# A change to a kernel

A Trainium2 kernel in raw Bass. Each change is traced through the code before it is run; then its result is given, and at the end why.

## The inputs

The reference program's inputs, by name, type and shape:

~~~text
x: float32 [16, 256, 512]
cond_2048: float32 [16, 512]
pos_BxS: int32 [16, 256]
mask_1x1xSxS_ff0: float32 [1, 1, 256, 256]
L0_cond_Wqkv: float32 [1536, 512]
L0_cond_q_bias: float32 [512]
L0_cond_v_bias: float32 [512]
L0_cond_scale_mul_log: float32 [1, 16, 1, 1]
L0_cond_Wproj: float32 [512, 512]
L0_cond_bproj: float32 [512]
L0_cond_Wada: float32 [3072, 512]
L0_cond_bada: float32 [3072]
L0_cond_Wfc1: float32 [2048, 512]
L0_cond_bfc1: float32 [2048]
L0_cond_Wfc2: float32 [512, 2048]
L0_cond_bfc2: float32 [512]
L1_cond_ln1_w: float32 [512]
L1_cond_ln1_tw: float32 [512, 512]
L1_cond_ln2_w: float32 [512]
L1_cond_ln2_tw: float32 [512, 512]
L1_cond_Wq: float32 [512, 512]
L1_cond_Wk: float32 [64, 512]
L1_cond_Wv: float32 [64, 512]
L1_cond_Wo: float32 [512, 512]
L1_cond_Wg: float32 [2048, 512]
L1_cond_Wu: float32 [2048, 512]
L1_cond_Wd: float32 [512, 2048]
~~~

## The kernel

This version passes the check below. Parts that the changes do not touch are left out, as marked.

~~~python
from contextlib import ExitStack, contextmanager
import numpy as np
import concourse.bass as bass
from concourse import mybir
F32 = mybir.dt.float32
F32R = mybir.dt.float32r
I32 = mybir.dt.int32
ACT = mybir.ActivationFunctionType
ALU = mybir.AluOpType
AX = mybir.AxisListType.X
P = 128
B, L, C = 16, 256, 512
CC = C // P
# ... lines 14 to 16 left out
HID = 4 * C
# ... lines 18 to 25 left out
def semaphores(nc, prefix):
    made = []
    def sem(name):
        made.append(nc.alloc_semaphore(name=f"{prefix}_{name}"))
        return made[-1]
    yield sem
    nc.clear_and_free_semaphores(made)
    nc.all_engine_barrier()
class At:
    def __init__(self, half, par):
        self.half, self.par = half + par // 2 if par // 2 else half, par % 2
    def __add__(self, k):
        return At(self.half, self.par + k)
    def __sub__(self, k):
        return At(self.half - 4, self.par + 8 - k)
    def count(self, per, k):
        return self.half * (2 * per) + (self.par * per + k)
    def value(self):
        return self.half * 2 + self.par
    def first(self):
        return isinstance(self.half, int) and self.value() == 0
    def live(self, n=B):
        return not isinstance(self.half, int) or 0 <= self.value() < n
# ... lines 49 to 54 left out
def split_products(eng, out, stat, mov, first, last):
    eng.matmul(out, stat[0], mov[0], start=first, stop=False)
    eng.matmul(out, stat[0], mov[1], start=False, stop=False)
    return eng.matmul(out, stat[1], mov[0], start=False, stop=last)
class ChunkWeights:
    def __init__(self, sem, name, tiles, drams, order):
        self.tiles, self.drams, self.order = tiles, drams, order
        self.loaded = [sem(f"{name}_loaded{n}") for n in range(len(order))]
        self.high_ready, self.low_ready = sem(f"{name}_high"), sem(f"{name}_low")
    def columns(self, n):
        key, first, last = self.order[n]
        w = self.tiles[key].width
        return self.tiles[key], slice(first * w, last * w), self.drams[key]
    def load(self, eng, n):
        tile, cols, dram = self.columns(n)
        eng.dma_start(tile.raw[:, cols], dram[:, cols]).then_inc(self.loaded[n], 16)
# ... lines 71 to 74 left out
    def rest(self, dve, n):
        tile, cols, _ = self.columns(n)
        dve.wait_ge(self.high_ready, n + 1)
        dve.tensor_tensor(tile.low[:, cols], tile.raw[:, cols], tile.high[:, cols].bitcast(F32), ALU.subtract).then_inc(self.low_ready, 1)
    def piece(self, key, chunk):
        return next(n for n, (k, first, last) in enumerate(self.order) if k == key and first <= chunk < last)
    def wait_for(self, eng, key, chunk):
        eng.wait_ge(self.low_ready, self.piece(key, chunk) + 1)
def aligned(nc):
    return -(-nc.sbuf_base // 32) * 32
class SplitTile:
    def __init__(self, nc, ctx, name, chunks, width, at=None, low_at=None):
# ... lines 87 to 90 left out
        if at is None:
            at = aligned(nc)
            ctx.enter_context(nc.sbuf_tensor(name + "_place", [P, 2 * chunks * width], F32))
# ... lines 94 to 96 left out
    def parts(self, pattern, **sizes):
        return [t[:, :].rearrange(pattern, **sizes) for t in (self.high, self.low)]
class DenseInput:
    TT, T, NJ = 2 * TB, 2 * L, HID // P
    SIZE = 4 * 9 * C * 2
    def __init__(self, nc, ctx, io, mods):
        self.small = {n: ctx.enter_context(nc.sbuf_tensor(f"m0_{n}", [P, w], F32)) for n, w in
# ... lines 104 to 107 left out
    def place(self, nc, sem, io, at):
        def tile(name, shape, dt=F32):
            nonlocal at
            t = nc.alloc_sbuf_tensor_at("m0_" + name, shape, dt, offset=at)
            at += 4 * int(np.prod(shape[1:]))
            return t
        self.xin = tile("xin", [P, self.TT, C])
        self.xn = tile("xn", [P, self.TT, C])
        self.h32 = tile("h32", [P, 2, self.T])
        self.hh = tile("hh", [P, CC, self.T], F32R)
        self.hl = tile("hl", [P, CC, self.T], F32R)
        self.up = SplitTile(nc, None, "m0_up", self.NJ, C, at)
        self.end = at + 8 * self.NJ * C
        self.x_loaded = [sem(f"x_loaded{i}") for i in range(self.TT)]
        self.b1_loaded, self.half_ready = sem("b1_loaded"), sem("half")
        self.stats_ready, self.mean_ready, self.var_ready, self.rstd_ready, self.xn_ready = [
            sem(n) for n in ("stats", "mean", "var", "rstd", "xn")]
        self.hT_ready, self.h32_ready, self.hh_ready, self.hl_ready = sem("hT"), sem("h32"), sem("hh"), sem("hl")
        order = [("up", 0, 1), ("up", 1, 2), ("up", 2, 4), ("down", 0, 1), ("down", 1, 2), ("up", 4, 6), ("down", 2, 4), ("up", 6, 8),
                 ("down", 4, 6), ("up", 8, 11), ("down", 6, 8), ("up", 11, 14), ("down", 8, 11), ("up", 14, 16), ("down", 11, 14),
                 ("down", 14, 16)]
        self.weights = ChunkWeights(sem, "w", {"up": self.up}, {"up": io["Wfc1T"], "down": io["Wfc2T"]}, order)
    def load(self, sp, x, b, t):
        wait(sp, self.xn_ready, (b - 1).count(self.TT, t + 1))
        sp.dma_start(self.xin[:, t, :], x[bass.ds((b.value() * self.TT + t) * P, P), :]).then_inc(self.x_loaded[t], 16)
# ... lines 133 to 138 left out
        TT = self.TT
# ... lines 140 to 154 left out
    def transposes(self, pe, ps, ident, b, c):
        if c == 0:
            pe.wait_ge(self.xn_ready, b.count(self.TT, self.TT))
        wait(pe, self.h32_ready, b.count(CC, c - 1))
# ... lines 159 to 161 left out
    def modulate(self, act, ps, b, c):
        act.wait_ge(self.hT_ready, b.count(CC, c + 1))
        wait(act, self.hl_ready, b.count(CC, c - 1))
# ... lines 165 to 167 left out
        ins.then_inc(self.h32_ready, 1)
    def high(self, act, b, c):
        act.wait_ge(self.h32_ready, b.count(CC, c + 1))
        act.activation(self.hh[:, c, :], self.h32[:, c % 2, :], ACT.Copy).then_inc(self.hh_ready, 1)
    def low(self, dve, b, c):
        dve.wait_ge(self.hh_ready, b.count(CC, c + 1))
        dve.tensor_tensor(self.hl[:, c, :], self.h32[:, c % 2, :], self.hh[:, c, :].bitcast(F32), ALU.subtract).then_inc(self.hl_ready, 1)
class AttentionInput:
    NQ = C + 2 * D1
    NA = NQ // 2
    def __init__(self, nc, ctx, mods):
        self.stats, self.mv, self.square, self.var, self.rstd, self.spacer, self.minus_half = [
            ctx.enter_context(nc.sbuf_tensor(f"a1_{n}", [P, w], F32)) for n, w in
            (("stats", 6), ("mv", 2), ("square", 1), ("var", TB), ("rstd", TB), ("spacer", 1), ("minus_half", 1))]
        self.mod = mods["mod1"][0]
    def place(self, nc, sem, io, at):
        def tile(name, shape, dt=F32):
            nonlocal at
            t = nc.alloc_sbuf_tensor_at("a1_" + name, shape, dt, offset=at)
            at += 4 * int(np.prod(shape[1:]))
            return t
        self.qkv = SplitTile(nc, None, "a1_qkv", 2 * CC, self.NA, at)
        at += 16 * CC * self.NA
        self.xin = tile("xin", [P, 2, TB, C])
        self.xn = tile("xn", [P, TB, C])
        self.h32 = tile("h32", [P, CC, L])
        self.hh = tile("hh", [P, CC, L], F32R)
        self.hl = tile("hl", [P, CC, L], F32R)
        self.end = at
        self.half_ready = sem("half")
        self.x_loaded = [sem(f"x_loaded{i}") for i in range(2)]
        self.stats_ready, self.mean_ready, self.square_ready, self.var_ready = sem("stats"), sem("mean"), sem("square"), sem("var")
        self.rstd_ready, self.xn_ready = sem("rstd"), sem("xn")
        self.hT_ready, self.h32_ready, self.hh_ready, self.hl_ready = sem("hT"), sem("h32"), sem("hh"), sem("hl")
        order = [("qkv", 0, 2), ("qkv", 2, 4), ("qkv", 4, 6), ("qkv", 6, 8), ("out", 0, 2), ("out", 2, 4)]
        self.weights = ChunkWeights(sem, "w", {"qkv": self.qkv}, {"qkv": io["Wqkv1T"], "out": io["WoT"]}, order)
    def load(self, sp, x, b, row=None):
        wait(sp, self.xn_ready, (b - 2).count(TB, TB))
        row = b.value() if row is None else row
        sp.dma_start(self.xin[:, b.par, :, :], x[bass.ds(row * L, L), :].rearrange("(t p) c -> p t c", p=P))\
            .then_inc(self.x_loaded[b.par], 16)
# ... lines 209 to 234 left out
    def modulate(self, act, ps, b, pair):
        wait(act, self.hl_ready, (b - 1).count(2, 2))
        act.wait_ge(self.hT_ready, b.count(2, pair + 1))
        for i in range(2):
            c = 2 * pair + i
            dst, scale = (self.h32[:, c, :], self.mod[:, b.value(), c:c + 1]) if b.live() else self.gated.row(b, c)
            act.activation(dst, ps[:, i * L:(i + 1) * L], ACT.Copy, scale=scale).then_inc(self.h32_ready, 1)
    def high(self, act, b, pair):
        act.wait_ge(self.h32_ready, b.count(CC, 2 * pair + 2))
        h32, hh, _ = self.rows(b, pair)
        act.activation(hh, h32, ACT.Copy).then_inc(self.hh_ready, 1)
    def low(self, dve, b, pair):
        dve.wait_ge(self.hh_ready, b.count(2, pair + 1))
        h32, hh, hl = self.rows(b, pair)
        dve.tensor_tensor(hl, h32, hh.bitcast(F32), ALU.subtract).then_inc(self.hl_ready, 1)
    def rows(self, b, pair):
        two = slice(2 * pair, 2 * pair + 2)
        if b.live():
            return self.h32[:, two, :], self.hh[:, two, :], self.hl[:, two, :]
        return self.gated.rows(b, two)
class GatedInput:
    KB = 1024
    PLACES = {"gate": (0, 16 * KB), "up": (32 * KB, 76 * KB), "down": (48 * KB, 92 * KB),
              "uh": 64 * KB, "gate32": 72 * KB, "xres": 108 * KB, "y": 116 * KB, "u32": 124 * KB, "ul": 128 * KB}
# ... lines 259 to 266 stand in the diff
        at = base + -(-(aligned(nc) - base) // 2048) * 2048
        T = 2 * L
        def tile(name, shape, dt=F32):
            nonlocal at
            t = nc.alloc_sbuf_tensor_at("m1_" + name, shape, dt, offset=at)
            at += 4 * int(np.prod(shape[1:]))
            return t
        self.start = at
        self.xin = tile("xin", [P, 2 * TB, C])
        self.xn = tile("xn", [P, 2 * TB, C])
        self.h32 = tile("h32", [P, CC, T])
        self.hh = tile("hh", [P, 2, CC, T], F32R)
        self.hl = tile("hl", [P, 2, CC, T], F32R)
        self.end = at
    def row(self, b, c):
        i = b.value() - B
        return self.h32[:, c, i * L:(i + 1) * L], self.mod[:, i, c:c + 1]
    def rows(self, b, two):
        of = slice((b.value() - B) * L, (b.value() - B + 1) * L)
        return self.h32[:, two, of], self.hh[:, 0, two, of], self.hl[:, 0, two, of]
def attention_l0(nc, io, scratch, mods, dense):
    with ExitStack() as ctx:
        def sb(name, shape, dt=F32):
            return ctx.enter_context(nc.sbuf_tensor("a0_" + name, shape, dt))
        def pb(name, shape):
            return ctx.enter_context(nc.psum_tensor("a0_" + name, shape, F32))
        sem = ctx.enter_context(semaphores(nc, "a0"))
        G = 4
        NG = H0 // G
# ... lines 296 to 299 left out
        hh = sb("hh", [P, CC, L], F32R)
        qk = sb("qk", [P, TB, 2 * C])
        hl = sb("hl", [P, CC, L], F32R)
        square = sb("square", [P, 2 * C])
        wqkv_base = aligned(nc)
        tiles = {"qkv": SplitTile(nc, ctx, "a0_qkv", 3 * CC, C), "proj": SplitTile(nc, ctx, "a0_proj", CC, C)}
# ... lines 306 to 333 left out
        rstd = sb("rstd", [P, TB])
        ss = sb("ss", [P, TB, 2 * H0])
        norm = sb("norm", [P, TB, 2 * H0])
        inv = sb("inv", [P, TB, 2 * H0])
        nmax = sb("nmax", [P, NP, TB])
        psF = [pb(f"psF{i}", [P, C]) for i in range(4)]
        psS = [pb(f"psS{i}", [P, TB, L]) for i in range(G)]
        consts_loaded, const_ready, half_ready = sem("consts_loaded"), sem("const_ready"), sem("half_ready")
        x_loaded = [sem(f"x_loaded{i}") for i in range(2)]
        gamma_loaded = [sem(f"gamma_loaded{i}") for i in range(2)]
        res_loaded = [sem(f"res_loaded{i}") for i in range(TB)]
# ... lines 345 to 347 left out
        hT_ready, h32_ready, hh_ready, hl_ready = sem("hT"), sem("h32"), sem("hh"), sem("hl")
# ... lines 349 to 358 left out
        oTh_ready, oTl_ready = sem("oTh"), sem("oTl")
        proj_ready, y_bias, y_gamma, y_ready = sem("proj"), sem("y_bias"), sem("y_gamma"), sem("y_ready")
        CONSTS = 16 * 5
        order = [("qkv", i, i + 2) for i in range(0, 3 * CC, 2)] + [("proj", 0, 2), ("proj", 2, 4)]
        weights = ChunkWeights(sem, "w", tiles, {"qkv": io["WqkvT"], "proj": io["WprojT"]}, order)
# ... lines 364 to 388 left out
        def place(use):
            return next((i, [n for n, _ in uses].index(use)) for i, uses in enumerate(F_USES) if use in [n for n, _ in uses])
# ... lines 391 to 412 left out
        with nc.Block() as block:
            @block.sync
            def _(sp):
                def load_front(b):
                    wait(sp, xn_ready, (b - 2).count(TB, TB))
                    sp.dma_start(xin[:, b.par, :, :], io["x"][bass.ds(b.value() * L, L), :].rearrange("(t p) c -> p t c", p=P))\
                      .then_inc(x_loaded[b.par], 16)
# ... lines 420 to 428 left out
                def store(b, t):
                    wait(sp, y_ready, b.count(TB, t + 1))
                    sp.dma_start(scratch["x1"][bass.ds(b.value() * L + t * P, P), :], y[:, t, :]).then_inc(stored[t], 16)
# ... lines 432 to 437 left out
                def store_gamma(i, n):
                    sp.wait_ge(feat_ready, i + 1)
                    sp.dma_start(scratch["gamma"][:, n * C:(n + 1) * C], gam[:, :]).then_inc(gam_stored, 16)
# ... lines 441 to 501 left out
            def _(pool):
# ... lines 503 to 533 left out
                def body(b):
# ... lines 535 to 537 left out
                    ahead = (b + 2).live()
# ... lines 539 to 585 left out
            def _(act):
# ... lines 587 to 661 left out
                def body(b):
# ... lines 663 to 665 left out
                    ahead = (b + 2).live()
# ... lines 667 to 743 left out
            def _(pe):
# ... lines 745 to 848 left out
                def body(b):
# ... lines 850 to 852 left out
                    ahead = (b + 2).live()
# ... lines 854 to 965 left out
            def _(dve):
# ... lines 967 to 1143 left out
                def body(b):
# ... lines 1145 to 1147 left out
                    ahead = (b + 2).live()
# ... lines 1149 to 1261 left out
                    if b.value() == B:
                        dense.weights.rest(dve, 0)
                        by_feature(7)
                        dense.weights.rest(dve, 1)
                        dense.weights.rest(dve, 2)
# ... lines 1267 to 1271 left out
                    if ahead:
                        low_h(b + 2, 1)
                over_batches(body, first=0)
def over_blocks(body, first=-2):
    over_batches(body, B // 2, first)
def mlp_l0(nc, io, scratch, mods, dense, sem, attend):
    with ExitStack() as ctx:
        def sb(name, shape, dt=F32):
            return ctx.enter_context(nc.sbuf_tensor("m0_" + name, shape, dt))
        def pb(name, shape):
            return ctx.enter_context(nc.psum_tensor("m0_" + name, shape, F32))
        place = sb("place", [P, (dense.end - aligned(nc)) // 4])
        NJ = HID // P
        TT = 2 * TB
        T = TT * P
        NB = B // 2
        DOWN, ACT_LAG = 3, 1
        weights = dense.weights
        tiles = weights.tiles
        tiles["down"] = SplitTile(nc, ctx, "m0_down", NJ, C)
        W1 = tiles["up"].parts("p (j k n) -> p j k n", j=NJ, k=CC)
        W2 = tiles["down"].parts("p (j n) -> p j n", j=NJ)
        hh, hl, b1 = dense.hh, dense.hl, dense.small["b1"]
# ... lines 1295 to 1297 left out
        ident = sb("ident", [P, P])
        act32 = sb("act32", [P, 2, T])
        uh = sb("uh", [P, 4, T], F32R)
        ul = sb("ul", [P, 4, T], F32R)
        y = sb("y", [P, TT, C])
        psT = [pb(f"psT{i}", [P, T]) for i in range(2)]
        psU = [pb(f"psU{i}", [P, T]) for i in range(2)]
        psD = [pb(f"psD{i}", [P, C]) for i in range(TT)]
        consts_loaded = sem("consts_loaded")
        res_loaded = [sem(f"res_loaded{i}") for i in range(2)]
        stored = [sem(f"stored{i}") for i in range(TT)]
        gamma_loaded = sem("gamma_loaded")
        hT_ready, hl_ready = dense.hT_ready, dense.hl_ready
        up_ready, act_ready, uh_ready, ul_ready, down_ready = sem("up"), sem("act"), sem("uh"), sem("ul"), sem("down")
# ... lines 1312 to 1317 left out
        PIECES_AT = {0: (3, 4, 5), 1: (6, 7), 2: (8, 9), 3: (10, 11), 4: (12, 13), 5: (14, 15)}
# ... lines 1319 to 1326 left out
        with nc.Block() as block:
            @block.sync
            def _(sp):
# ... lines 1330 to 1343 left out
                def store(b, t):
# ... lines 1345 to 1348 left out
                    sp.dma_start(scratch["x2"][bass.ds((b.value() * TT + t) * P, P), :], y[:, t, :]).then_inc(stored[t], 16)
# ... lines 1350 to 1353 left out
                def load_next():
                    sp.wait_ge(dense.xn_ready, NB * TT)
                    sp.wait_ge(dense.hT_ready, NB * CC)
                    sp.wait_ge(dense.hl_ready, NB * CC)
                    for n in range(TAKEN):
                        attend.weights.load(sp, n)
                def load_next_input():
                    sp.wait_ge(up_ready, NB * NJ)
# ... lines 1362 to 1388 left out
            def _(pool):
# ... lines 1390 to 1402 left out
                pool.memset(attend.minus_half[:, :], -0.5).then_inc(attend.half_ready, 1)
                pool.wait_ge(attend.half_ready, 1)
# ... lines 1405 to 1418 left out
            def _(act):
                act.wait_ge(dense.b1_loaded, 16)
                def gelu(b, j):
                    act.wait_ge(up_ready, b.count(NJ, j + 1))
                    wait(act, ul_ready, b.count(NJ, j - 1))
                    act.activation(act32[:, j % 2, :], psU[j % 2][:, :], ACT.Gelu_apprx_tanh, bias=b1[:, j:j + 1]).then_inc(act_ready, 1)
# ... lines 1425 to 1427 left out
                def modulate(b, c):
                    dense.modulate(act, psT[c % 2], b, c)
                    if c == 0:
                        wait(act, up_ready, (b - 1).count(NJ, NJ))
# ... lines 1432 to 1451 left out
            def _(pe):
# ... lines 1453 to 1455 left out
                def up(b, j):
                    if b.first():
                        weights.wait_for(pe, "up", j)
                    wait(pe, act_ready, b.count(NJ, j - 1))
                    for k in range(CC):
                        if j == 0:
                            pe.wait_ge(hl_ready, b.count(CC, k + 1))
                        last = split_products(pe, psU[j % 2][:, :], [w[:, j, k, :] for w in W1],
                                              (hh[:, k, :], hl[:, k, :]), k == 0, k == CC - 1)
                    last.then_inc(up_ready, 1)
# ... lines 1466 to 1500 left out
            def _(dve):
# ... lines 1502 to 1526 left out
                def body(b):
                    for s in range(NJ):
# ... lines 1529 to 1539 left out
                        if b.value() == NB and s == 0:
# ... lines 1541 to 1544 left out
                            for t in range(TB):
                                attend.normalise(dve, At(0, 0), t)
# ... lines 1547 to 1549 left out
                            attend.low(dve, At(0, 0), 0)
                            last_residual(3)
                            attend.low(dve, At(0, 0), 1)
                        pieces(b + 1, s, statistics, STATS_AT)
                        pieces(b + 1, s, normalise, NORM_AT)
                        if s == NJ - 1 and (b + 1).live(NB):
# ... lines 1556 to 1562 stand in the diff
        def pb(name, shape):
            return ctx.enter_context(nc.psum_tensor("a1_" + name, shape, F32))
        place = sb("place", [P, (attend.end - aligned(nc)) // 4])
        G = 2
        NG = H1 // G
# ... lines 1568 to 1572 left out
        weights = attend.weights
        tiles = weights.tiles
# ... lines 1575 to 1577 left out
        hh, hl = attend.hh, attend.hl
# ... lines 1579 to 1589 left out
        y = sb("y", [P, TB, C])
        ident = sb("ident", [P, P])
# ... lines 1592 to 1598 stand in the diff
        rope_loaded = [sem(f"rope_loaded{i}") for i in range(2)]
        res_loaded = [sem(f"res_loaded{i}") for i in range(TB)]
        stored = [sem(f"stored{i}") for i in range(TB)]
        h32_ready, hl_ready = attend.h32_ready, attend.hl_ready
# ... lines 1603 to 1607 left out
        oTh_ready, oTl_ready = sem("oTh"), sem("oTl")
# ... lines 1609 to 1615 left out
        def place(use):
            return next((i, [n for n, _ in uses].index(use)) for i, uses in enumerate(F_USES) if use in [n for n, _ in uses])
# ... lines 1618 to 1624 left out
        def wait_bank(eng, use, b):
            bank, at = place(use)
# ... lines 1627 to 1634 left out
                    wait(eng, taken, bb.count(per, k))
                    return
# ... lines 1637 to 1642 stand in the diff
                sp.dma_start(ident[:, :], io["ident"]).then_inc(consts_loaded, 16)
                def load_rope(b):
                    wait(sp, sin_ready, (b - 2).count(TB, TB))
                    sp.dma_start(rope[:, b.par, :, :, :].rearrange("p t s f -> p t (s f)"),
                                 scratch["rope"][:, bass.ds(b.value() * TB, TB), :]).then_inc(rope_loaded[b.par], 16)
                def load_back(b):
                    for t in range(TB):
                        wait(sp, y_ready, (b - 1).count(TB, t + 1))
                        sp.dma_start(xres[:, t, :], scratch["x2"][bass.ds(b.value() * L + t * P, P), :]).then_inc(res_loaded[t], 16)
                def store(b, t):
                    wait(sp, y_ready, b.count(TB, t + 1))
                    sp.dma_start(scratch["x3"][bass.ds(b.value() * L + t * P, P), :], y[:, t, :]).then_inc(stored[t], 16)
                def body(b):
# ... lines 1656 to 1665 left out
                    if b.value() == B - 1:
                        sp.wait_ge(qb_ready, B * TB)
                        sp.wait_ge(attend.hl_ready, B * 2)
# ... lines 1669 to 1682 left out
            def _(pool):
                def root_mean_square(b, t):
                    attend.root(pool, b, t)
                def rotate(b, t):
                    pool.wait_ge(sin_ready, b.count(TB, t + 1))
                    wait(pool, t_ready, (b - 2).count(3, 3))
                    for i, op in ((0, ALU.subtract), (1, ALU.add)):
                        pool.tensor_tensor(rot[:, b.par, t, 0:HK, i, :], by_cos[:, t, :, i, :], by_sin[:, t, :, i, :], op)
                        last = pool.tensor_tensor(rot[:, b.par, t, HK:HK + 1, i, :], by_cos[:, t, H1:HK, i, :],
# ... lines 1692 to 1699 left out
                def body(b):
# ... lines 1701 to 1703 left out
                    ahead = (b + 2).live(B + 2)
# ... lines 1705 to 1726 left out
            def _(act):
# ... lines 1728 to 1766 left out
                def body(b):
# ... lines 1768 to 1770 left out
                    ahead = (b + 2).live(B + 1)
# ... lines 1772 to 1831 left out
            def _(pe):
# ... lines 1833 to 1837 left out
                def project_qkv(b, t, part):
                    use, ready = ((f"qa{t}", qa_ready), (f"qb{t}", qb_ready))[part]
# ... lines 1840 to 1846 left out
                    last.then_inc(ready, 1)
# ... lines 1848 to 1885 left out
                def project_out(b, t):
# ... lines 1887 to 1889 left out
                    pe.wait_ge(oTl_ready, b.count(NG, NG))
# ... lines 1891 to 1895 left out
                def drain():
                    b = At(0, B - 1)
                    def partial(t, ps, groups):
                        for g in groups:
                            pe.wait_ge(oTl_ready, b.count(NG, g + 1))
# ... lines 1901 to 1907 left out
                    pe.wait_ge(oTl_ready, b.count(NG, 2))
# ... lines 1909 to 1917 left out
                def body(b):
# ... lines 1919 to 1921 left out
                    ahead = (b + 2).live(B + 1)
# ... lines 1923 to 1968 left out
                        transposes_kq(b + 1, 1)
# ... lines 1970 to 1977 stand in the diff
                    attend.root_mean_square(dve, b, t)
                def normalise(b, t):
                    attend.normalise(dve, b, t)
                def low_h(b, pair):
                    attend.low(dve, b, pair)
# ... lines 1983 to 2009 left out
                def output_low(b, g):
                    dve.wait_ge(oTh_ready, b.count(NG, g + 1))
                    dve.tensor_tensor(oTl[:, b.par, g, :], bank_of(f"o{g}")[:, 0:L], oTh[:, b.par, g, :].bitcast(F32), ALU.subtract)\
                       .then_inc(oTl_ready, 1)
# ... lines 2014 to 2019 left out
                def body(b):
# ... lines 2021 to 2023 left out
                    ahead = (b + 2).live(B + 1)
# ... lines 2025 to 2078 left out
                    if ahead:
# ... lines 2080 to 2087 left out
                        score_max(b + 1, 0)
                    if b.value() == B - 1:
                        for n in range(len(gated.TAKEN)):
                            gated.first.rest(dve, n)
                over_batches(body, first=-1)
def mlp_l1(nc, io, scratch, mods, gated):
    with ExitStack() as ctx:
        def sb(name, shape, dt=F32):
            return ctx.enter_context(nc.sbuf_tensor(f"m1_{name}", shape, dt))
        def pb(name, shape):
            return ctx.enter_context(nc.psum_tensor(f"m1_{name}", shape, F32))
        sem = ctx.enter_context(semaphores(nc, "m1"))
        NH = HID // 2
        NJ = NH // P
        TT = 2 * TB
        T = TT * P
        NB = B // 2
        NV = 2 * NB
        DOWN = 2
        tiles = gated.tiles
        def at(name, shape, dt=F32):
            return nc.alloc_sbuf_tensor_at(f"m1_{name}", shape, dt, offset=gated.base + gated.PLACES[name])
        WG, WU = [tiles[n].parts("p (j k n) -> p j k n", j=NJ, k=CC) for n in ("gate", "up")]
# ... lines 2111 to 2113 left out
        mod = mods["mod1"][1]
        xin, xn, h32, hh, hl = gated.xin, gated.xn, gated.h32, gated.hh, gated.hl
        gate = at("gate32", [P, 2, T])
        u32 = at("u32", [P, 2, T])
        uh = at("uh", [P, 4, T], F32R)
        ul = at("ul", [P, 4, T], F32R)
        assert gated.base + gated.PLACES["ul"] + 4 * 4 * T <= gated.start
        place = sb("place", [P, (gated.end - aligned(nc)) // 4])
        ident = sb("ident", [P, P])
        minus_half = sb("minus_half", [P, TT])
        spacer = sb("spacer", [P, 1])
        stats, mv, square = sb("stats", [P, TT, 6]), sb("mv", [P, TT, 2]), sb("square", [P, TT])
        var, rstd = sb("var", [P, TT]), sb("rstd", [P, TT])
        psT = [pb(f"psT{i}", [P, T]) for i in range(2)]
        psG, psU = pb("psG", [P, T]), pb("psU", [P, T])
        psD = [pb(f"psD{i}", [P, C]) for i in range(TT)]
        consts_loaded, const_ready = sem("consts_loaded"), sem("const_ready")
        x_loaded = [sem(f"x_loaded{i}") for i in range(TT)]
        res_loaded = [sem(f"res_loaded{i}") for i in range(TT)]
        stored = [sem(f"stored{i}") for i in range(TT)]
        stats_ready, mean_ready, square_ready, var_ready = sem("stats"), sem("mean"), sem("square"), sem("var")
# ... lines 2135 to 2141 stand in the diff
        for j in range(NJ):
            order += [(n, j + 2, j + 3) for n in ("gate", "up") if j + 2 < NJ] + [("down", j, j + 1)]
        order2 = [(n, j, j + 1) for j in range(NJ) for n in ("gate", "up")]
        LOADS_AT = {NB - 1: {s: [("gate", s), ("up", s)] + [("down", s - DOWN - 1)] * (s > DOWN) for s in range(NJ)},
                    NB: {s: [("down", NJ + s - DOWN - 1)] for s in range(DOWN + 1)}}
        TAKES_AT = {NB - 1: {s: [n for m in (LOADS_AT[NB - 1][s - 1],) for n in m] for s in range(1, NJ)},
                    NB: {0: LOADS_AT[NB - 1][NJ - 1]} | {s + 1: LOADS_AT[NB][s] for s in range(DOWN + 1)}}
        order2 = [(n, j, j + 1) for b in (NB - 1, NB) for s in sorted(TAKES_AT[b]) for n, j in TAKES_AT[b][s]]
# ... lines 2150 to 2155 stand in the diff
        STATS_AT, ROOT_AT, NORM_AT = {1: (0, 1), 2: (2, 3)}, {3: (0,)}, {4: (0, 1), 5: (2, 3)}
        HT_AT = {6: (0, 1), 7: (2, 3)}
        OUT_AT = DOWN
        def half_of(b):
            return b.value() // NB
        def second(b):
            return isinstance(b.half, int) and b.value() == NB
        def hidden_rows(b):
            rows = bass.ds((b - NB * half_of(b)).value(), 1)
            return scratch["hidden"][:, rows, :].rearrange("p b n -> p (b n)")
# ... lines 2166 to 2178 left out
        with nc.Block() as block:
            @block.sync
            def _(sp):
                def load_front(b, t):
                    wait(sp, xn_ready, (b - 2).count(TT, t + 1))
                    sp.dma_start(xin[:, t, :], scratch["x3"][block_rows(b, t), :])\
                      .then_inc(x_loaded[t], 16)
                def load_hidden(b):
                    sp.wait_ge(hl_ready, (b - 2).count(CC, CC))
                    sp.wait_ge(hidden_stored, 16 * NB)
                    sp.dma_start(h32[:, :, :].rearrange("p c t -> p (c t)"), hidden_rows(b)).then_inc(hidden_loaded, 16)
                def store_hidden(b):
                    wait(sp, h32_ready, (b - 1).count(CC, CC))
                    sp.dma_start(hidden_rows(b), h32[:, :, :].rearrange("p c t -> p (c t)")).then_inc(hidden_stored, 16)
                def load_residual(b, t):
                    wait(sp, y_ready, (b - 1).count(TT, t + 1))
                    if half_of(b) == 1:
                        sp.wait_ge(stored[t], (b - NB).count(16, 16))
                    src = scratch[("x3", "x3h")[half_of(b)]]
                    sp.dma_start(xres[:, t, :], src[block_rows(b, t), :]).then_inc(res_loaded[t], 16)
                def store(b, t):
# ... lines 2200 to 2208 stand in the diff
                    if back:
                        for t in range(TT):
# ... lines 2211 to 2217 stand in the diff
                        for t in range(TT):
                            store(b - 1, t)
                    if ahead and half_of(b + 1) == 0:
                        store_hidden(b + 1)
                over_both_halves(body)
                for t in range(TT):
                    sp.wait_ge(stored[t], 16 * NV)
# ... lines 2225 to 2237 left out
            def _(act):
                def silu(b, j):
                    act.wait_ge(g_ready, b.count(NJ, j + 1))
                    wait(act, u32_ready, b.count(NJ, j - 1))
                    act.activation(gate[:, j % 2, :], psG[:, :], ACT.Silu).then_inc(gate_ready, 1)
                def high_u(b, j):
                    act.wait_ge(u32_ready, b.count(NJ, j + 1))
                    wait(act, down_ready, b.count(NJ, j - 3))
                    act.activation(uh[:, j % 4, :], u32[:, j % 2, :], ACT.Copy).then_inc(uh_ready, 1)
                def modulate(b, c):
                    if c == 0:
                        wait(act, up_ready, (b - 2).count(NJ, NJ))
                        wait(act, hidden_stored, (b - 1).count(16, 16))
                    act.wait_ge(hT_ready, (b - 1).count(CC, c + 1))
                    wait(act, hl_ready, (b - 2).count(CC, c + 1))
# ... lines 2253 to 2255 left out
                    ins.then_inc(h32_ready, 1)
                    act.wait_ge(h32_ready, (b - 1).count(CC, c + 1))
                    act.activation(hh[:, b.par, c, :], h32[:, c, :], ACT.Copy).then_inc(hh_ready, 1)
                def high_h(b, c):
                    if c == 0:
                        act.wait_ge(hidden_loaded, (b - NB).count(16, 16))
                        act.wait_ge(up_ready, (b - 2).count(NJ, NJ))
                    act.activation(hh[:, b.par, c, :], h32[:, c, :], ACT.Copy).then_inc(hh_ready, 1)
                def body(b):
                    for s in range(NJ):
# ... lines 2266 to 2276 left out
                        for key, j in turning(LOADS_AT, b, s):
                            act.wait_ge({"gate": g_ready, "up": up_ready, "down": down_ready}[key], NJ * (NB - 1) + j + 1)
# ... lines 2279 to 2281 left out
            def _(pe):
                def transposes_h(b, c):
# ... lines 2284 to 2286 left out
                    wait(pe, h32_ready, (b - 1).count(CC, c - 1))
# ... lines 2288 to 2290 left out
                def hidden(b, j, ps, weight, key, ready):
                    if b.first() and (key, j, j + 1) not in gated.TAKEN:
                        weights.wait_for(pe, key, j)
                    if second(b):
                        weights2.wait_for(pe, key, j)
# ... lines 2296 to 2298 left out
                    last.then_inc(ready, 1)
                def gate_and_up(b, j):
                    if j == 0:
                        wait(pe, hl_ready, (b - 1).count(CC, CC))
                    wait(pe, gate_ready, b.count(NJ, j))
                    hidden(b, j, psG, WG, "gate", g_ready)
                    wait(pe, u32_ready, b.count(NJ, j))
                    hidden(b, j, psU, WU, "up", up_ready)
                def down(b, j):
# ... lines 2308 to 2312 left out
                    for t in range(TT):
                        if j == 0:
                            wait(pe, y_ready, (b - 1).count(TT, t + 1))
                        last = split_products(pe, psD[t][:, :], (uh[:, j % 4, t * P:(t + 1) * P], ul[:, j % 4, t * P:(t + 1) * P]),
                                              [w[:, j, :] for w in WD], j == 0, j == NJ - 1)
                    last.then_inc(down_ready, 1)
                def last_downs():
                    b = At(0, NV - 1)
                    for t in range(TT):
                        for j in range(NJ - DOWN, NJ):
                            pe.wait_ge(ul_ready, b.count(NJ, j + 1))
                            last = split_products(pe, psD[t][:, :], (uh[:, j % 4, t * P:(t + 1) * P], ul[:, j % 4, t * P:(t + 1) * P]),
                                                  [w[:, j, :] for w in WD], j == 0, j == NJ - 1)
                        last.then_inc(last_down[t], 1)
# ... lines 2327 to 2333 stand in the diff
                            down(bb, j)
                        if b.value() == NV and s == 0:
# ... lines 2336 to 2338 left out
            def _(dve):
# ... lines 2340 to 2358 left out
                def low_h(b, c):
                    dve.wait_ge(hh_ready, (b - 1).count(CC, c + 1))
                    dve.tensor_tensor(hl[:, b.par, c, :], h32[:, c, :], hh[:, b.par, c, :].bitcast(F32), ALU.subtract)\
                       .then_inc(hl_ready, 1)
                def product(b, j):
                    dve.wait_ge(gate_ready, b.count(NJ, j + 1))
                    dve.wait_ge(up_ready, b.count(NJ, j + 1))
                    dve.tensor_tensor(u32[:, j % 2, :], psU[:, :], gate[:, j % 2, :], ALU.mult).then_inc(u32_ready, 1)
                    dve.wait_ge(uh_ready, b.count(NJ, j + 1))
                    dve.tensor_tensor(ul[:, j % 4, :], u32[:, j % 2, :], uh[:, j % 4, :].bitcast(F32), ALU.subtract).then_inc(ul_ready, 1)
# ... lines 2369 to 2376 left out
                def body(b):
                    for s in range(NJ):
                        if s == OUT_AT and (b - 1).live(NV):
                            for t in range(TT):
                                residual(b - 1, t)
                        if not (b + 1).first():
                            pieces(b + 1, s, low_h, HT_AT)
# ... lines 2384 to 2395 stand in the diff
def two_layers(nc, io, x4):
    shapes = {"gamma": [B, 2 * C], "rope": [P, B * TB, D1], "x1": [B * L, C], "x2": [B * L, C], "x3": [B * L, C], "x3h": [B * L, C],
              "hidden": [P, B // 2, CC * 2 * L]}
    scratch = {n: nc.dram_tensor(n, shape, F32, kind="Internal").ap() for n, shape in shapes.items()}
    scratch["x4"] = x4
    with ExitStack() as ctx:
        mods = {"mod0": [ctx.enter_context(nc.sbuf_tensor(f"mod0_{i}", [P, B, 2, CC], F32)) for i in range(2)],
                "mod1": [ctx.enter_context(nc.sbuf_tensor(f"mod1_{i}", [P, B, CC], F32)) for i in range(2)]}
        dense = DenseInput(nc, ctx, io, mods)
# ... lines 2405 to 2410 stand in the diff
            attention_l0(nc, io, scratch, mods, dense)
            sem1 = until_attention.enter_context(semaphores(nc, "a1"))
# ... lines 2413 to 2419 stand in the diff
    return np.ascontiguousarray(w.T.reshape(w.shape[1] // P, P, w.shape[0]).transpose(1, 0, 2))
def lay_out(a):
    flat = lambda w: by_contraction(w).reshape(P, -1)
    feat = lambda v: np.asarray(v).reshape(-1, P).T
    cont = np.ascontiguousarray
    NH = HID // 2
    by_block = lambda w: w.reshape(P, w.shape[1], -1, P).transpose(0, 2, 1, 3).reshape(P, -1)
    halves = {f"W{n}T{i}": by_block(by_contraction(a[f"L1_cond_W{n}"])[:, :, i * NH:(i + 1) * NH]) for n in "gu" for i in range(2)}
# ... lines 2428 to 2458 left out
def kernel(**inputs):
# ... lines 2460 to 2463 left out
    io = {n: nc.dram_tensor(n, a.shape, mybir.dt.from_np(a.dtype), kind="ExternalInput").ap() for n, a in arrays.items()}
# ... lines 2465 to 2468 left out
~~~

## The check

Each version is built for the chip and then run in the instruction-level simulator with its race detector on. The run must end, and the outputs must be finite and agree with the reference within bounds. A version can fail by a data race, a semaphore race, a deadlock, NaN or inf, wrong values, a read of memory that it has not written, or a refusal by the build. The simulator fills memory that was never written with NaN and refuses most reads of bytes that still belong to an earlier tile.

## Change 1, to the kernel above

~~~diff
--- before.py
+++ after.py
@@ -259,8 +259,9 @@
     TAKEN = (("gate", 0, 1), ("up", 0, 1), ("gate", 1, 2))
     def __init__(self, mods):
         self.mod = mods["mod1"][1]
-    def place(self, nc, sem, io, base):
+    def place(self, nc, sem, sem_kept, io, base):
         self.base = base
+        self.g_ready, self.up_ready = sem_kept("g"), sem_kept("up")
         self.tiles = {n: SplitTile(nc, None, f"m1_{n}", HID // 2 // P, C, base + high, base + low)
                       for n, (high, low) in ((n, self.PLACES[n]) for n in ("gate", "up", "down"))}
         self.first = ChunkWeights(sem, "m1_first", self.tiles, {"gate": io["WgT0"], "up": io["WuT0"]}, self.TAKEN)
@@ -1556,7 +1557,7 @@
                             for c in range(CC):
                                 low_h(b + 1, c)
                 over_blocks(body, 0)
-def attention_l1(nc, io, scratch, mods, attend, gated, base, sem):
+def attention_l1(nc, io, scratch, mods, attend, gated, base, sem, sem_kept):
     with ExitStack() as ctx:
         def sb(name, shape, dt=F32):
             return ctx.enter_context(nc.sbuf_tensor("a1_" + name, shape, dt))
@@ -1592,7 +1593,7 @@
         nmax = sb("nmax", [P, 2, G, TB])
         den = sb("den", [P, 2, G, TB])
         rd = sb("rd", [P, 2, G, TB])
-        gated.place(nc, sem, io, base)
+        gated.place(nc, sem, sem_kept, io, base)
         psF = [pb(f"psF{i}", [P, C]) for i in range(6)]
         psS = [pb(f"psS{i}", [P, TB, L]) for i in range(G)]
         consts_loaded = sem("consts_loaded")
@@ -1637,6 +1638,7 @@
         AHEAD = 4
         LAST_HT = [psF[2], psF[4]]
         LAST_OUT = psS[0][:, :, :].rearrange("p t l -> p (t l)")
+        FIRST_HIDDEN = {"gate": psF[2], "up": psF[3]}
         with nc.Block() as block:
             @block.sync
             def _(sp):
@@ -1970,8 +1972,20 @@
                     if now:
                         transposes_p(b, 5)
                         transposes_p(b, 6)
+                def first_hidden(key, ready):
+                    pe.wait_ge(attend.h32_ready, (B + 2) * CC)
+                    pe.wait_ge(attend.hl_ready, (B + 2) * 2)
+                    pe.wait_ge(oTl_ready, B * NG)
+                    gated.first.wait_for(pe, key, 0)
+                    parts = gated.tiles[key].parts("p (j k n) -> p j k n", j=HID // 2 // P, k=CC)
+                    for k in range(CC):
+                        last = split_products(pe, FIRST_HIDDEN[key][:, :], [w[:, 0, k, :] for w in parts],
+                                              (gated.hh[:, 0, k, :], gated.hl[:, 0, k, :]), k == 0, k == CC - 1)
+                    last.then_inc(ready, 1)
                 over_batches(body, B - 1, first=-1)
                 drain()
+                first_hidden("gate", gated.g_ready)
+                first_hidden("up", gated.up_ready)
             @block.vector
             def _(dve):
                 def root_mean_square(b, t):
@@ -2135,7 +2149,8 @@
         rstd_ready, xn_ready = sem("rstd"), sem("xn")
         hT_ready, h32_ready, hh_ready, hl_ready = sem("hT"), sem("h32"), sem("hh"), sem("hl")
         hidden_stored, hidden_loaded = sem("hidden_stored"), sem("hidden_loaded")
-        g_ready, gate_ready, up_ready, u32_ready = sem("g"), sem("gate"), sem("up"), sem("u32")
+        g_ready, up_ready = gated.g_ready, gated.up_ready
+        gate_ready, u32_ready = sem("gate"), sem("u32")
         last_down = [sem(f"last_down{t}") for t in range(TT)]
         uh_ready, ul_ready, down_ready, y_ready = sem("uh"), sem("ul"), sem("down"), sem("y")
         order = [("up", 1, 2)]
@@ -2150,6 +2165,7 @@
         names = {"gate": "g", "up": "u", "down": "d"}
         weights, weights2 = [ChunkWeights(sem, f"w{half}", tiles, {n: io[f"W{names[n]}T{half}"] for n in tiles}, o)
                              for half, o in ((0, order), (1, order2))]
+        AHEAD = 6
         PIECES_AT = {s: [n for n, (key, j, _) in enumerate(order) if s == (j if key == "down" else max(j - 2, 0))] for s in range(NJ)}
         def turning(table, b, s):
             return table.get(b.value(), {}).get(s, ()) if isinstance(b.half, int) else ()
@@ -2200,9 +2216,13 @@
                     sp.wait_ge(y_ready, b.count(TT, t + 1))
                     dst = scratch[("x3h", "x4")[half_of(b)]]
                     sp.dma_start(dst[block_rows(b, t), :], y[:, t, :]).then_inc(stored[t], 16)
-                for n in range(len(order)):
+                for n in range(AHEAD):
                     weights.load(sp, n)
+                for t in range(TT):
+                    load_front(At(0, 1), t)
                 sp.dma_start(ident[:, :], io["ident"]).then_inc(consts_loaded, 16)
+                for n in range(AHEAD, len(order)):
+                    weights.load(sp, n)
                 def body(b):
                     back = (b - 1).live(NV)
                     ahead = (b + 1).live(NV)
@@ -2211,7 +2231,7 @@
                             load_residual(b - 1, t)
                     if ahead and half_of(b + 1) == 1:
                         load_hidden(b + 1)
-                    if ahead and half_of(b + 1) == 0 and not (b + 1).first():
+                    if ahead and half_of(b + 1) == 0 and (b + 1).value() > 1:
                         for t in range(TT):
                             load_front(b + 1, t)
                     if back:
@@ -2327,7 +2347,7 @@
                 def body(b):
                     for s in range(NJ):
                         pieces(b + 1, s, transposes_h, HT_AT)
-                        if b.live(NV):
+                        if b.live(NV) and not (b.first() and s == 0):
                             gate_and_up(b, s)
                         bb, j = (b, s - DOWN) if s >= DOWN else (b - 1, NJ + s - DOWN)
                         if bb.live(NV) and b.value() < NV:
@@ -2384,12 +2404,12 @@
                             hidden_pieces(b + 1, s, low_h)
                         if b.live(NV):
                             product(b, s)
+                        if b.first():
+                            for n in PIECES_AT[s]:
+                                weights.rest(dve, n)
                         if not (b + 1).first():
                             pieces(b + 1, s, statistics, STATS_AT)
                             pieces(b + 1, s, normalise, NORM_AT)
-                        if b.first():
-                            for n in PIECES_AT[s]:
-                                weights.rest(dve, n)
                         for key, j in turning(TAKES_AT, b, s):
                             weights2.rest(dve, weights2.piece(key, j))
                 over_both_halves(body)
@@ -2405,6 +2425,7 @@
         attend = AttentionInput(nc, ctx, mods)
         attend.gated = gated = GatedInput(mods)
         top = aligned(nc)
+        sem2 = ctx.enter_context(semaphores(nc, "m1_first"))
         with ExitStack() as until_attention, ExitStack() as until_dense:
             sem = until_dense.enter_context(semaphores(nc, "m0"))
             dense.place(nc, sem, io, top)
@@ -2413,7 +2434,7 @@
             attend.place(nc, sem1, io, top)
             mlp_l0(nc, io, scratch, mods, dense, sem, attend)
             until_dense.close()
-            attention_l1(nc, io, scratch, mods, attend, gated, top, sem1)
+            attention_l1(nc, io, scratch, mods, attend, gated, top, sem1, sem2)
         mlp_l1(nc, io, scratch, mods, gated)
 def by_contraction(w):
     w = np.asarray(w)
~~~

### Trace

1. Hunks in order.
- `GatedInput.place` takes `sem_kept` and makes semaphores `g` and `up` from it.
- `attention_l1` takes `sem_kept` and hands it on.
- `FIRST_HIDDEN` names `psF[2]` and `psF[3]`.
- The attention PE gains `first_hidden` for gate and up after `drain()`.
- `mlp_l1` takes `g_ready` and `up_ready` from `gated`, and gets `AHEAD = 6`.
- SP in `mlp_l1` loads 6 weight pieces, the four `xin` tiles of block 1, `ident`, then the other pieces. The body's guard becomes `(b + 1).value() > 1`.
- PE skips `gate_and_up` at b=0, s=0.
- DVE does `weights.rest` before `statistics` and `normalise`.
- `two_layers` opens `sem2` on `ctx`.

2. Does the result stand where `mlp_l1` reads it? In attention, each `psF` is 512 fp32 = 2 KiB, one bank, so six of them fill banks 0-5. Each `psS` is 2·256·4 = 2 KiB, banks 6 and 7. In `mlp_l1`, `psT` takes banks 0 and 1, `psG` bank 2, `psU` bank 3, `psD` banks 4-7. With allocation in the order of creation, gate goes to `psF[2]` = `psG` and up to `psF[3]` = `psU`. The Trainium skill's PSUM page says that nothing resets data or bits within a process, so the sums remain. `silu(0,0)` reads `psG[:, :]` and `product(0,0)` reads `psU[:, :]`, both full bank.

3. Are the operands of `first_hidden` complete? `modulate` increments `h32_ready` twice per pair, 4 per batch, so 18 batches give 72 = `(B + 2) * CC`. `low` increments `hl_ready` once per pair: 36 = `(B + 2) * 2`. Each `low` waits for `hh_ready`, so `hh` is complete too. Batches 16 and 17 go to `hh[:, 0, two, 0:256]` and `[256:512]`, both halves of the 512 columns read. Index 0 is `b.par` of block 0. Weights: `wait_for(pe, "gate", 0)` waits `low_ready` ≥ 1 and `"up"` ≥ 2. DVE issues three `gated.first.rest` calls at b = B-1. The stationary slice `w[:, 0, k, :]` is 128×128, moving is 128×512; start is at k=0 only.

4. Is bank 2 or 3 still being read when PE overwrites it? `LAST_HT = [psF[2], psF[4]]`: its reader is `attend.modulate` on ACT, whose increments end at 72, awaited. An `o{g}` bank is read by ACT for `oTh`, then by DVE in `output_low`, which waits for `oTh_ready`; `oTl_ready` ≥ B·NG covers both readers. Score and value banks of the last batch feed those outputs, so they are earlier in the chain. The projection result of the last batch is not covered by these waits. `LAST_OUT` is `psS[0]`, bank 6; the bank of the other row tile stands in `F_USES` and in `drain`, left out. That one place cannot be closed from the print, and no printed line puts it on bank 2 or 3.

5. Could PE's new waits close a cycle? `rest` on DVE needs the high part, which needs SP's loads; printed SP waits there are `qb_ready` ≥ B·TB and `hl_ready` ≥ B·2, both earlier than the tail. Nothing printed in attention waits for `g_ready` or `up_ready`. The tail therefore waits only on work that does not wait on it.

6. Do the two semaphores survive? `sem2` is entered on `ctx` before `until_attention`, so leaving the inner `with` clears `a1` but not `m1_first`. Their numbers lie among those of `a1`; could clearing `a1` reset them? The clear takes the list `made`. The running code closes `m0`, whose later members are made after `attend.place`, while `a1` semaphores such as `attend.hl_ready` keep counts that attention later totals to B·2. A range clear would break those totals already. Names `m1_first_g` and `m1_first_up` differ from `a1_m1_first_high`.

7. Counts in `mlp_l1`. `g_ready` and `up_ready` enter at 1. `silu(0,0)` needs 1. PE at s=1 waits `gate_ready` ≥ 1 before writing `psG`, and `u32_ready` ≥ 1 before writing `psU`; these come after the reads of j=0. It then raises both to 2. At block 1, s=0 the count becomes 9, as `b.count(8, 1)` wants. The last-pass waits `NJ * (NB - 1) + j + 1` keep their meaning, as the skipped pair is replaced by exactly one increment each.

8. Waits removed with the skipped call at b=0, s=0: `hl_ready` at (b-1).count(4,4) = 0, `gate_ready` 0, `u32_ready` 0, and no weight wait because both pieces are in `TAKEN`. At s=1, gate 1 is also in `TAKEN`, and up 1 waits on piece 0 of `order`. Nothing of value is lost.

9. SP. `load_front(At(0, 1), t)`: b-2 is At(-4, 7), folded to half -1, par 1, count -8+4+t+1 = t-3 ≤ 0, so no wait is due, the same value the body used for block 1. The new guard drops blocks 0 and 1 and keeps 2 to 7, so each is loaded once. Could `value() > 1` meet a loop register? `store` indexes a tuple by `half_of(b)`, `b.value() // NB`, which needs a Python int on every trip, so the comparison is on ints. `len(order)` is 1+12+8 = 21 > 6, and piece order is unchanged.

10. DVE reorder. At stage s, `rest` waits for the high part of the same stage. Could its engine be held by `statistics` of the same stage? `ROOT_AT` is 3 after statistics at 1 and 2; normalise at 4 and 5 feeds transposes at 6 and 7. Every printed consumer is a later stage. `product` still precedes `rest`, so `ul` and `u32` progress. The take's exact place is left out, but this table leaves a stage between.

11. Race on `xin`: the stack exit has `nc.all_engine_barrier()` before `mlp_l1`. The early DMA thus comes after it. `scratch["x3"]` was also read at the start of this phase before; its final `stored` waits are left out.

12. Weighing: counts, banks, operand halves and semaphore lifetimes agree. The riskiest access is PE's write of `psF[3]` after `drain()`, closed for the output banks by `pe.wait_ge(oTl_ready, B * NG)` and open only for the unseen projection bank. The forecast is a pass, with a data race there as the main alternative.

Verdict before the run: it passes the check (chance of passing: 77 in 100).

### Result

The version read memory that it had not written, or went out of bounds.

~~~text
RuntimeError: Attempt to read data for psum tensor m1_psG (id: 27) accessed memory that's potentially conflicting with
  - a1_psF2 (line 1565, 
~~~

## Why change 1 failed

Another version passed the same check. Against the failing version (the hunks that bear on the fault; 4 others are left out):

~~~diff
--- before.py
+++ after.py
@@ -337,7 +337,7 @@
         norm = sb("norm", [P, TB, 2 * H0])
         inv = sb("inv", [P, TB, 2 * H0])
         nmax = sb("nmax", [P, NP, TB])
-        psF = [pb(f"psF{i}", [P, C]) for i in range(4)]
+        psF = kept
         psS = [pb(f"psS{i}", [P, TB, L]) for i in range(G)]
         consts_loaded, const_ready, half_ready = sem("consts_loaded"), sem("const_ready"), sem("half_ready")
         x_loaded = [sem(f"x_loaded{i}") for i in range(2)]
@@ -1301,8 +1301,7 @@
         uh = sb("uh", [P, 4, T], F32R)
         ul = sb("ul", [P, 4, T], F32R)
         y = sb("y", [P, TT, C])
-        psT = [pb(f"psT{i}", [P, T]) for i in range(2)]
-        psU = [pb(f"psU{i}", [P, T]) for i in range(2)]
+        psT, psU = kept[0:2], kept[2:4]
         psD = [pb(f"psD{i}", [P, C]) for i in range(TT)]
         consts_loaded = sem("consts_loaded")
         res_loaded = [sem(f"res_loaded{i}") for i in range(2)]
@@ -1594,7 +1593,7 @@
         den = sb("den", [P, 2, G, TB])
         rd = sb("rd", [P, 2, G, TB])
         gated.place(nc, sem, sem_kept, io, base)
-        psF = [pb(f"psF{i}", [P, C]) for i in range(6)]
+        psF = [pb(f"psF{i}", [P, C]) for i in range(2)] + kept[2:4] + kept[0:2]
         psS = [pb(f"psS{i}", [P, TB, L]) for i in range(G)]
         consts_loaded = sem("consts_loaded")
         rope_loaded = [sem(f"rope_loaded{i}") for i in range(2)]
@@ -2138,8 +2137,7 @@
         spacer = sb("spacer", [P, 1])
         stats, mv, square = sb("stats", [P, TT, 6]), sb("mv", [P, TT, 2]), sb("square", [P, TT])
         var, rstd = sb("var", [P, TT]), sb("rstd", [P, TT])
-        psT = [pb(f"psT{i}", [P, T]) for i in range(2)]
-        psG, psU = pb("psG", [P, T]), pb("psU", [P, T])
+        psT, psG, psU = kept[0:2], kept[2], kept[3]
         psD = [pb(f"psD{i}", [P, C]) for i in range(TT)]
         consts_loaded, const_ready = sem("consts_loaded"), sem("const_ready")
         x_loaded = [sem(f"x_loaded{i}") for i in range(TT)]
@@ -2425,17 +2423,18 @@
         attend = AttentionInput(nc, ctx, mods)
         attend.gated = gated = GatedInput(mods)
         top = aligned(nc)
+        kept = [ctx.enter_context(nc.psum_tensor(f"kept{i}", [P, C], F32)) for i in range(4)]
         sem2 = ctx.enter_context(semaphores(nc, "m1_first"))
         with ExitStack() as until_attention, ExitStack() as until_dense:
             sem = until_dense.enter_context(semaphores(nc, "m0"))
             dense.place(nc, sem, io, top)
-            attention_l0(nc, io, scratch, mods, dense)
+            attention_l0(nc, io, scratch, mods, dense, kept)
             sem1 = until_attention.enter_context(semaphores(nc, "a1"))
             attend.place(nc, sem1, io, top)
-            mlp_l0(nc, io, scratch, mods, dense, sem, attend)
+            mlp_l0(nc, io, scratch, mods, dense, sem, attend, kept)
             until_dense.close()
-            attention_l1(nc, io, scratch, mods, attend, gated, top, sem1, sem2)
-        mlp_l1(nc, io, scratch, mods, gated)
+            attention_l1(nc, io, scratch, mods, attend, gated, top, sem1, sem2, kept)
+        mlp_l1(nc, io, scratch, mods, gated, kept)
 def by_contraction(w):
     w = np.asarray(w)
     return np.ascontiguousarray(w.T.reshape(w.shape[1] // P, P, w.shape[0]).transpose(1, 0, 2))
~~~

`first_hidden` fills `FIRST_HIDDEN = {"gate": psF[2], "up": psF[3]}`, tensors that `attention_l1` enters on its own `ExitStack` through `pb`. They are released when that function ends. `mlp_l1` then creates a new tensor `psG`, which the message shows on the bytes of `a1_psF2`. With `if b.live(NV) and not (b.first() and s == 0)`, PE no longer writes `psG` before the first `silu(b, 0)` reads `psG[:, :]`. That is likely the read refused: the message names the two tensors but no instruction. The bytes still belong to the earlier tensor. The deciding rule is the check's statement, confirmed by the message. Before the change, `hidden(b, 0, psG, ...)` wrote first and took the bank over. `psU` over `psF[3]` would meet the same refusal (not run).

The repair allocates `kept` on the outer `ctx` and uses `kept[2]` and `kept[3]` as both `psF[2]`, `psF[3]` and `psG`, `psU`, so writer and reader share one tensor. Because eight banks exist, the earlier phases must share `kept` too. This fixes ownership and ends the reliance on allocation order; the data path stays the same.

On a chip the finished sums would stay in the bank: the Trainium skill's PSUM page says nothing resets its data. The message confirms the gate overlap, and the phase exit has a barrier, so for this fault only the checker objects.

The trace in hindsight. Step 2 went wrong. It quotes that nothing resets PSUM data or bits and concludes "so the sums remain". That is true of the chip, but the forecast concerned a check that "refuses most reads of bytes that still belong to an earlier tile". The step matched banks by address and never asked under which name the bytes were written. The printed `ctx.enter_context(nc.psum_tensor("a1_" + name, ...))`, the separate `pb("psG", [P, T])` and the skipped first `gate_and_up` already showed a read of `psG` with no write to it. Step 6 examined lifetime for semaphores only, and step 12 left tensor lifetimes out. Step 8 counted only the waits that went with the skipped call, so its "Nothing of value is lost" missed the first write to `psG` under that name, which this check needed.

Step 10 is loose: "this table leaves a stage between" fails for up piece 1, taken at s=0 and used at s=1. The printed `weights.wait_for` still orders it.

The race left open in step 4 is not in the passing version as far as its run shows: `first_hidden` and its waits are unchanged there, and the race detector reported nothing.

To carry over. When a change computes a result in one phase and reads it in the next, check that writer and reader use the same live tensor, because a matching PSUM bank under a newly allocated name is refused by this check.
